# A change to a kernel

A Trainium2 kernel in raw Bass. Each change is traced through the code before it is run; then its result is given, and at the end why.

## The inputs

From the reference program:

~~~python
kernel_name = 'mk_adaln_d1_jaxref_r8_9651f8'
~~~

The reference program's inputs, by name, type and shape:

~~~text
L0_attn_x: float32 [16, 256, 128]
L0_attn_Wq: float32 [128, 128]
L0_attn_bq: float32 [128]
L0_attn_Wk: float32 [128, 128]
L0_attn_bk: float32 [128]
L0_attn_Wv: float32 [128, 128]
L0_attn_bv: float32 [128]
L0_attn_Wo: float32 [128, 128]
L0_attn_bo: float32 [128]
L0_attn_W1: float32 [128, 512]
L0_attn_b1: float32 [512]
L0_attn_W2: float32 [512, 128]
L0_attn_b2: float32 [128]
L0_attn_g1: float32 [128]
L0_attn_beta1: float32 [128]
L0_attn_g2: float32 [128]
L0_attn_beta2: float32 [128]
L0_ffn_W_r: float32 [128, 128]
L0_ffn_W_k: float32 [128, 128]
L0_ffn_W_v: float32 [128, 128]
L0_ffn_mu_r: float32 [128]
L0_ffn_mu_k: float32 [128]
L0_c: float32 [16, 128]
L0_wmod: float32 [128, 768]
~~~

## The kernel

This version passes the check below. Parts that the changes do not touch are left out, as marked.

~~~python
from contextlib import ExitStack
import numpy as np
import concourse.bass as bass
from concourse import mybir
F32 = mybir.dt.float32
BF16 = mybir.dt.bfloat16
ALU = mybir.AluOpType
ACT = mybir.ActivationFunctionType
S, L, D = 16, 256, 128
NC = L // 128
H, DH = 16, 8
FF = 4
EPS_ATTN = 1e-6
EPS_LN = 1e-5
WARM = 8
STEPS_DEEP = 4
G1, BETA1, MU, B1, BQ, B2, G2, BETA2, BO, COLS = (S + i for i in (0, 1, 2, 4, 8, 9, 10, 11, 12, 15))
CA, CB, SA, SB, MOVE, KEEP, FIRST, SABO, KINDS = 0, 1, 2, 3, 4, 6, 8, 10, 11
G_ROW, GB_ROW, GATE_ROW = range(3)
def build(nc, a, out, scratch):
    with ExitStack() as ctx:
        def sb(name, shape, dt=F32):
            return ctx.enter_context(nc.sbuf_tensor(name, shape, dt))
        def sem(name):
            return ctx.enter_context(nc.semaphore(name))
        banks = [ctx.enter_context(nc.psum_tensor(f"bank{i}", [128, 512], F32)) for i in range(8)]
# ... lines 27 to 31 left out
        wrT, wkT, wvT = (mix_w[:, i, :] for i in range(3))
        cols = sb("cols", [128, COLS])
# ... lines 34 to 42 left out
        beta1_b2 = sb("beta1_b2", [128, 1])
# ... lines 44 to 48 left out
        modT = sb("modT", [128, KINDS, S])
# ... lines 50 to 78 left out
        rden = sb("rden", [128, NC, H])
        att = sb("att", [128, NC, D])
        attT = sb("attT", [128, L])
        ny = sb("ny", [128, NC, D])
        x1T = sb("x1T", [128, L])
# ... lines 84 to 86 left out
        x2 = [sb(f"x2_{p}", [128, NC, D]) for p in range(2)]
        n3 = sb("n3", [128, NC, D])
        keepT = sb("keepT", [128, 2, L])
        mixT = sb("mixT", [128, 2, L])
        tanh_r = sb("tanh_r", [128, NC, D])
        relu_k = sb("relu_k", [128, L])
        ksqT = sb("ksqT", [128, L])
        wv_gate = sb("wv_gate", [128, D])
        prod = sb("prod", [128, NC, D])
        out_sb = sb("out_sb", [128, NC, D])
        NORMS = ("n1", "ny", "z", "n3")
# ... lines 98 to 108 left out
        stored = sem("stored")
# ... lines 110 to 119 left out
        (hT_ok, x1T_ok, expk_ok, expq_ok, attT_ok, hida_ok, hidb_ok, keep_ok, a_ok, tanh_ok, reluk_ok, ksq_ok) = map(
            sem, ("hT_ok x1T_ok expk_ok expq_ok attT_ok hida_ok hidb_ok keep_ok a_ok tanh_ok reluk_ok "
                 "ksq_ok").split())
        (n1_ok, ny_ok, n3_ok, k_ok, q_ok, wvm_ok, kvr_ok, den_ok, rden_ok, att_ok, z1_ok, x2_ok, mix_ok,
         prod_ok) = map(sem, ("n1_ok ny_ok n3_ok k_ok q_ok wvm_ok kvr_ok den_ok rden_ok att_ok z1_ok x2_ok mix_ok "
                              "prod_ok").split())
        stats_ok = {n: sem(f"stats_ok_{n}") for n in NORMS}
        mv_ok = {n: sem(f"mv_ok_{n}") for n in NORMS}
        s16_ok, kv_ok, xb_ok, wvg_ok, out_ok, pair_ok = map(sem, "s16_ok kv_ok xb_ok wvg_ok out_ok pair_ok".split())
        vare_ok = {n: sem(f"vare_ok_{n}") for n in NORMS}
        rstd_ok = {n: sem(f"rstd_ok_{n}") for n in NORMS}
        x_dram = a["x"].rearrange("s (c p) d -> p (s c) d", p=128)
        out_dram = out.rearrange("s (c p) d -> s p c d", p=128)
        def chunked(bank):
            return bank[:, 0:NC * D].rearrange("p (c d) -> p c d", c=NC)
        def steps(eng, step):
            for t in range(STEPS_DEEP + 1):
                step(0, t)
            with eng.Fori(STEPS_DEEP // 2, S // 2 - 1) as j:
                for off in (1, 2):
                    step(j, off)
            for t in range(S - 1, S + STEPS_DEEP):
                step(0, t)
        def live(j, off):
            return not isinstance(j, int) or 0 <= off < S
        def draining(j, off):
            return isinstance(j, int) and off >= S
        def hidden_bank(j, off):
            return banks[3] if draining(j, off) else banks[6]
        def need(eng, signal, count, most=S):
            if isinstance(count, int):
                count = min(count, most)
                if count <= 0:
                    return
            eng.wait_ge(signal, count)
        block = ctx.enter_context(nc.Block())
        @block.sync
        def _(sp):
            sp.dma_start(x_all[:, 0:NC, :], x_dram[:, 0:NC, :]).then_inc(x_in[0], 16)
            sp.dma_start(wmod[:, 0:2 * D], a["wmod"][:, 0:2 * D]).then_inc(wmod_loaded[0], 16)
            sp.dma_start(kqvo[:, 0:2, :], a["kqvo"][:, 0:2, :]).then_inc(kq_loaded, 16)
            sp.dma_start(kqvo[:, 2:4, :], a["kqvo"][:, 2:4, :]).then_inc(wvo_loaded, 16)
            sp.dma_start(x_all[:, NC:4 * NC, :], x_dram[:, NC:4 * NC, :]).then_inc(x_in[1], 16)
            sp.dma_start(wmod[:, 2 * D:], a["wmod"][:, 2 * D:]).then_inc(wmod_loaded[1], 16)
            sp.wait_ge(bv_ok, 1)
            sp.dma_start(scratch["bv"], bv_rows[:, :]).then_inc(bv_stored, 16)
            sp.wait_ge(bv_stored, 16)
            def load_bv(j, off):
                if not live(j, off):
                    return
                s, p = 2 * j + off, off % 2
                need(sp, kvr_ok, s - 1)
                sp.dma_start(bv_row[p][:, :], scratch["bv"][bass.ds(s, 1), :].broadcast_to([128, D])).then_inc(bv_in[p], 16)
            def load_gm(j, off):
                if not live(j, off):
                    return
                s, p = 2 * j + off, off % 2
                need(sp, wvg_ok, s - 1)
                sp.dma_start(gm_rows[p][:, :, :],
                             scratch["rows"][bass.ds(s, 1), :, :].broadcast_to([128, 3, D])).then_inc(gm_in[p], 16)
            def store(j, off):
                if not live(j, off):
                    return
                s = 2 * j + off
                need(sp, out_ok, s + 1)
                sp.dma_start(out_dram[bass.ds(s, 1), :, :, :].squeeze(0), out_sb[:, :, :]).then_inc(stored, 16)
            load_bv(0, 0)
            load_bv(0, 1)
            sp.dma_start(w12[:, :, :], a["w12"]).then_inc(w12_loaded, 16)
            sp.dma_start(x_all[:, 4 * NC:, :], x_dram[:, 4 * NC:, :]).then_inc(x_in[2], 16)
            sp.wait_ge(rows_ok, 1)
            sp.dma_start(scratch["rows"], mod_rows[:, :, :]).then_inc(rows_stored, 16)
            sp.wait_ge(rows_stored, 16)
            def step(j, off):
                if not isinstance(j, int) or off > 0:
                    load_bv(j, off + 1)
                load_gm(j, off - 2)
                store(j, off - 4)
            steps(sp, step)
            sp.wait_ge(stored, 16 * S)
        @block.scalar
        def _(act):
            act.dma_start(cols[:, :], a["cols"]).then_inc(cols_loaded, 16)
            act.wait_ge(const_dve, 2)
            nc.scalar.activation(table_load[:, :], neg1[:, :], ACT.Tanh)
            act.dma_start(bias3[:, :], a["bk"].rearrange("(a d) -> a d", a=1).broadcast_to([3, D])).then_inc(bias_loaded, 16)
            act.wait_ge(cols_loaded, 16)
            nc.scalar.activation(tanh_c[:, :], cols[:, 0:S], ACT.Tanh, scale=0.5).then_inc(tanh_c_ok, 1)
            act.dma_start(mix_w[:, :, :], a["mix_w"]).then_inc(mix_loaded, 16)
            act.wait_ge(cols_ok, 1)
            def mod_col(kind, s):
                return modT[:, kind, bass.ds(s, 1)]
            def step(j, off):
                t = 2 * j + off
                sa, sb_, sd, sc = t, t - 1, t - 2, t - 4
                if live(j, off):
                    need(act, y_mm, sa - 1)
                    need(act, hT_mm, sa + 1)
                    nc.scalar.activation(hT[off % 2][:, :], banks[0][:, 0:L], ACT.Identity, scale=mod_col(CA, sa),
                                         bias=mod_col(SABO, sa)).then_inc(hT_ok, 1)
                if live(j, off - 2):
                    need(act, x1T_mm, sd + 1)
                    nc.scalar.activation(x1T[:, :], banks[7][:, 0:L], ACT.Identity, scale=cols[:, G1:G1 + 1],
                                         bias=beta1_b2[:, :]).then_inc(x1T_ok, 1)
                if live(j, off - 4):
                    need(act, mix_ok, sc)
                    need(act, h2T_mm, sc + 1)
                    if isinstance(j, int) and sc == 0:
                        act.wait_ge(shift_cols, 2)
                    nc.scalar.activation(keepT[:, :, 0:1], modT[:, FIRST:FIRST + 2, bass.ds(sc, 1)], ACT.Copy)
                    for i in range(2):
                        last = nc.scalar.activation(keepT[:, i, 1:L], banks[2][:, 0:L - 1], ACT.Identity,
                                                    scale=mod_col(KEEP + i, sc), bias=mod_col(SB, sc))
                    last.then_inc(keep_ok, 1)
                if live(j, off):
                    need(act, k_mm, sa + 1)
                    nc.scalar.activation(exp_k[:, :, :], chunked(banks[4]), ACT.Exp, bias=neg1[:, :]).then_inc(expk_ok, 1)
                    if isinstance(j, int) and t == 0:
                        act.wait_ge(bq_ok, 1)
                    need(act, q_ok, sa)
                    need(act, q_mm, sa + 1)
                    nc.scalar.activation(exp_q[:, :], banks[5][:, 0:L], ACT.Exp, bias=bq_col[:, :])
                    nc.scalar.activation(relu_q[:, :], banks[5][:, 0:L], ACT.Relu, bias=bq_col[:, :]).then_inc(expq_ok, 1)
                if live(j, off - 2):
                    if isinstance(j, int) and sd == 0:
                        act.wait_ge(b1_ok, 1)
                    need(act, w1a_mm, sd + 1)
                    for f in range(2):
                        last = nc.scalar.activation(hid[:, f, :], banks[7][:, f * L:(f + 1) * L], ACT.Relu, bias=b1_cols[:, f:f + 1])
                    last.then_inc(hida_ok, 1)
                if live(j, off - 1):
                    need(act, attT_mm, sb_ + 1)
# ... lines 252 to 258 left out
                if live(j, off):
                    act.wait_ge(wvo_loaded, 16)
                    need(act, kv_mm, sa)
                    nc.scalar.activation(wv_mod[:, :], wv, ACT.Copy, scale=mod_col(CA, sa)).then_inc(wvm_ok, 1)
                    need(act, aks_mm, sa + 1)
                    nc.scalar.activation(a_sb[:, :], banks[3][:, 0:D + 1], ACT.Copy).then_inc(a_ok, 1)
                if live(j, off - 4):
                    need(act, kk_mm, sc + 1)
                    nc.scalar.activation(relu_k[:, :], banks[2][:, 0:L], ACT.Relu).then_inc(reluk_ok, 1)
                    need(act, reluk_ok, sc + 1)
                    nc.scalar.activation(ksqT[:, :], relu_k[:, :], ACT.Square).then_inc(ksq_ok, 1)
                    need(act, prod_ok, sc)
                    need(act, r_mm, sc + 1)
                    nc.scalar.activation(tanh_r[:, :, :], chunked(banks[4]), ACT.Tanh, scale=0.5).then_inc(tanh_ok, 1)
                if isinstance(j, int) and t == 1:
                    act.wait_ge(gates_turned, 1)
                    nc.scalar.activation(mod_rows[:, :, :], banks[2][0:S, D:4 * D].rearrange("p (k d) -> p k d", k=3),
                                         ACT.Copy).then_inc(rows_ok, 1)
            steps(act, step)
        @block.gpsimd
        def _(pool):
            nc.gpsimd.memset(ident[:, :], 0.0).then_inc(const_pool, 1)
            nc.gpsimd.memset(headmask[:, :, :], 1.0).then_inc(const_pool, 1)
            pool.wait_ge(const_pool, 2)
            nc.gpsimd.affine_select(out=ident[:, :], in_=ident[:, :], compare_op=ALU.not_equal, fill=1.0, base=0,
                                    pattern=[[-1, 128]], channel_multiplier=1).then_inc(const_pool, 1)
            nc.gpsimd.affine_select(out=headmask[:, :, :], in_=headmask[:, :, :], compare_op=ALU.is_ge, fill=0.0,
                                    base=0, pattern=[[-DH, H], [0, DH]], channel_multiplier=1).then_inc(const_pool, 1)
            pool.wait_ge(const_pool, 4)
            nc.gpsimd.affine_select(out=headmask[:, :, :], in_=headmask[:, :, :], compare_op=ALU.is_ge, fill=0.0,
                                    base=DH - 1, pattern=[[DH, H], [0, DH]], channel_multiplier=-1).then_inc(const_pool, 1)
            pool.dma_start(bv_in_rows[:, :], a["bv"].rearrange("(a d) -> a d", a=1).broadcast_to([S, D])).then_inc(bv_loaded, 16)
            pool.wait_ge(const_dve, 5)
            def norm_scale(name, count):
                need(pool, mv_ok[name], count)
                nc.gpsimd.tensor_tensor(vare[name][:, :], mv[name][:, :, 1], eps[:, :], ALU.add).then_inc(vare_ok[name], 1)
                need(pool, vare_ok[name], count)
                nc.gpsimd.tensor_tensor(rstd[name][:, :], vare[name][:, :], power[:, :], ALU.pow).then_inc(rstd_ok[name], 1)
            norm_scale("n1", 1)
            def step(j, off):
                t = 2 * j + off
                sa, sb_, sd, sp_, sc = t, t - 1, t - 2, t - 3, t - 4
                if live(j, off + 1):
                    norm_scale("n1", sa + 2)
                if live(j, off - 4):
                    need(pool, v_mm, sc)
                    if isinstance(j, int) and sc == 0:
                        pool.wait_ge(mix_loaded, 16)
                    nc.gpsimd.tensor_tensor(wv_gate[:, :], wvT, gm_rows[off % 2][:, GATE_ROW, :],
                                            ALU.mult).then_inc(wvg_ok, 1)
                if live(j, off):
                    need(pool, aks_mm, sa)
                    need(pool, k_ok, sa + 1)
                    nc.gpsimd.tensor_tensor(k_pair[:, :], k_sb[:, 0, :], k_sb[:, 1, :], ALU.add).then_inc(pair_ok, 1)
                if live(j, off - 3):
                    norm_scale("n3", sp_ + 1)
                if live(j, off):
                    need(pool, a_ok, sa + 1)
                    nc.gpsimd.tensor_tensor(kvs[:, D:D + H], headmask[:, :, 0], ksum.broadcast_to([128, H]),
                                            ALU.mult).then_inc(s16_ok, 1)
                if live(j, off - 1):
                    norm_scale("ny", sb_ + 1)
                if live(j, off):
                    need(pool, kvr_ok, sa + 1)
                    nc.gpsimd.tensor_tensor(kvs[:, 0:D], kv_raw[:, :], headmask[:, :, :].rearrange("p h d -> p (h d)"),
                                            ALU.mult).then_inc(kv_ok, 1)
                if live(j, off - 2):
                    need(pool, x2_ok, sd)
                    need(pool, gm_in[off % 2], 16 * (j + (off - 2) // 2 + 1), 16 * S)
                    nc.gpsimd.tensor_tensor(xb[:, :, :], x_all[:, bass.ds(NC * sd, NC), :],
                                            gm_rows[off % 2][:, GB_ROW:GB_ROW + 1, :].broadcast_to([128, NC, D]),
                                            ALU.add).then_inc(xb_ok, 1)
                    norm_scale("z", sd + 1)
                if live(j, off - 4):
                    need(pool, stored, 16 * sc, 16 * S)
                    need(pool, prod_ok, sc + 1)
                    nc.gpsimd.tensor_tensor(out_sb[:, :, :], x2[off % 2][:, :, :], prod[:, :, :],
                                            ALU.add).then_inc(out_ok, 1)
            steps(pool, step)
        @block.vector
        def _(dve):
            nc.vector.memset(warm[:, :], 1.0).then_inc(warm_ok, 1)
            nc.vector.memset(ones[:, :], 1.0).then_inc(const_dve, 1)
# ... lines 342 to 345 left out
            def norm_stats(name, source):
                for c in range(NC):
                    ins = nc.vector.bn_stats(stats[name][:, c, :], source(c))
                ins.then_inc(stats_ok[name], 1)
            def norm_mv(name, count=None):
                if count is not None:
                    dve.wait_ge(const_dve, 1)
                    need(dve, stats_ok[name], count)
                for c in range(NC):
                    ins = nc.vector.bn_aggr(mv[name][:, c, :], stats[name][:, c, :])
                ins.then_inc(mv_ok[name], 1)
            def normalise(name, dest, source, count, signal):
                need(dve, rstd_ok[name], count)
                for c in range(NC):
                    last = nc.vector.tensor_scalar(dest[:, c, :], source(c), mv[name][:, c, 0:1], rstd[name][:, c:c + 1],
                                                   ALU.subtract, ALU.mult)
                last.then_inc(signal, 1)
            def gate_columns():
                raw = banks[2][:, 2 * S:4 * S].rearrange("p (k s) -> p k s", k=2)
                nc.vector.tensor_scalar(gate_sign[:, :, :], raw, 0.0, 2.0, ALU.is_ge, ALU.mult)
                nc.vector.tensor_scalar(gate_pos[:, :, :], raw, 0.25, None, ALU.max).then_inc(gate_ok, 1)
                dve.wait_ge(gate_ok, 1)
                nc.vector.scalar_tensor_tensor(gate_size[:, :, :], raw, -1.0, gate_pos[:, :, :], ALU.mult,
                                               ALU.max).then_inc(gate_ok, 1)
                dve.wait_ge(gate_ok, 2)
                nc.vector.scalar_tensor_tensor(gates[:, :, :], gate_sign[:, :, :], -1.0, gate_size[:, :, :], ALU.add,
                                               ALU.mult).then_inc(gate_ok, 1)
                dve.wait_ge(gate_ok, 3)
                nc.vector.tensor_scalar(gate_cols[:, G_ROW, :], gates[:, 0, :], cols[:, G2:G2 + 1], None, ALU.mult)
                nc.vector.tensor_scalar(gate_cols[:, GB_ROW, :], gates[:, 0, :], cols[:, BETA2:BETA2 + 1], None, ALU.mult)
                nc.vector.tensor_scalar(gate_cols[:, GATE_ROW, :], gates[:, 1, :], 0.5, None, ALU.mult).then_inc(gate_ok, 1)
            def x_chunk(j, off):
                return lambda c: x_all[:, bass.ds(NC * (2 * j + off) + c, 1), :].squeeze(1)
# ... lines 379 to 381 left out
            dve.wait_ge(tanh_c_ok, 1)
            nc.vector.scalar_tensor_tensor(silu2[:, :], tanh_c[:, :], 1.0, cols[:, 0:S], ALU.add, ALU.mult).then_inc(silu_ok, 1)
            dve.wait_ge(silu_ok, 1)
            nc.vector.tensor_scalar(siluT[:, :], silu2[:, :], 0.5, None, ALU.mult).then_inc(silu_ok, 1)
            dve.wait_ge(const_pool, 3)
            nc.vector.tensor_scalar(part_mask[:, 0:1], ident[0:3, 0:1], 1.0, None, ALU.subtract)
            nc.vector.tensor_scalar(part_mask[:, 1:2], ident[0:3, 2:3], -1.0, None, ALU.mult).then_inc(parts, 1)
            nc.vector.tensor_tensor(beta1_b2[:, :], cols[:, BETA1:BETA1 + 1], cols[:, B2:B2 + 1], ALU.add)
            dve.wait_ge(cols_mm, 1)
            nc.vector.tensor_scalar(modT[:, CA, :], banks[1][:, 0:S], 1.0, None, ALU.add)
            nc.vector.tensor_scalar(modT[:, SABO, :], banks[1][:, S:2 * S], cols[:, BO:BO + 1], None, ALU.add)
            nc.vector.tensor_copy(modT[:, SA, :], banks[1][:, S:2 * S]).then_inc(cols_ok, 1)
            normalise("n1", n1[0], x_chunk(0, 0), 1, n1_ok)
            dve.wait_ge(bias_mm, 1)
            nc.vector.tensor_tensor(bq_col[:, :], cols[:, BQ:BQ + 1], banks[6][:, 0:1], ALU.subtract).then_inc(bq_ok, 1)
            dve.wait_ge(bias_loaded, 16)
            nc.vector.scalar_tensor_tensor(bias_k[:, :], bias3[:, :], 1.0, banks[6][0:3, D:2 * D], ALU.add,
                                           ALU.subtract).then_inc(parts, 1)
            source = bias_k
            for i in range(2):
# ... lines 402 to 405 left out
                nc.vector.scalar_tensor_tensor(dest[:, :], high[i][:, :], part_mask[:, i:i + 1], source[:, :], ALU.mult,
                                               ALU.add).then_inc(parts, 1)
                source = rest
            dve.wait_ge(bv_loaded, 16)
            dve.wait_ge(bv_mm, 1)
            nc.vector.tensor_tensor(bv_rows[:, :], banks[3][0:S, 0:D], bv_in_rows[:, :], ALU.add).then_inc(bv_ok, 1)
            def second_columns():
                dve.wait_ge(cols_mm, 2)
                nc.vector.tensor_scalar(modT[:, CB, :], banks[2][:, 0:S], 1.0, None, ALU.add)
                nc.vector.tensor_copy(modT[:, SB, :], banks[2][:, S:2 * S]).then_inc(cols_ok, 1)
            def shift_columns():
                dve.wait_ge(cols_ok, 2)
                for i in range(2):
                    mu = cols[:, MU + i:MU + i + 1]
                    nc.vector.tensor_scalar(modT[:, FIRST + i, :], modT[:, SB, :], mu, None, ALU.mult)
                    last = nc.vector.tensor_scalar(modT[:, MOVE + i, :], modT[:, CB, :], mu, None, ALU.mult)
                last.then_inc(shift_cols, 1)
                dve.wait_ge(shift_cols, 1)
                nc.vector.tensor_tensor(modT[:, KEEP:KEEP + 2, :], modT[:, CB:CB + 1, :].broadcast_to([128, 2, S]),
                                        modT[:, MOVE:MOVE + 2, :], ALU.subtract).then_inc(shift_cols, 1)
            def step_end(j, off):
                t = 2 * j + off
                sd, sc = t - 2, t - 4
                z = chunked(banks[6])
                if live(j, off - 2):
                    need(dve, z_mm, sd + 1)
                    norm_stats("z", lambda c: z[:, c, :])
                if live(j, off - 4):
                    need(dve, tanh_ok, sc + 1)
                    need(dve, v_mm, sc + 1)
                    nc.vector.scalar_tensor_tensor(prod[:, :, :], tanh_r[:, :, :], 1.0, chunked(banks[5]), ALU.add,
                                                   ALU.mult).then_inc(prod_ok, 1)
                if live(j, off - 2):
                    norm_mv("z", sd + 1)
            def step(j, off):
                t = 2 * j + off
                sa, sb_, sd, sp_, sc = t, t - 1, t - 2, t - 3, t - 4
                u = banks[1][:, 0:NC * (D + H)].rearrange("p (c e) -> p c e", c=NC)
# ... lines 444 to 446 left out
                step_end(j, off - 1)
                def q_elu():
                    need(dve, expq_ok, sa + 1)
                    nc.vector.scalar_tensor_tensor(qT[:, :], exp_q[:, :], 1.0, relu_q[:, :], ALU.min,
                                                   ALU.add).then_inc(q_ok, 1)
                def mix():
                    need(dve, keep_ok, sc + 1)
                    for i in range(2):
                        last = nc.vector.scalar_tensor_tensor(mixT[:, i, :], banks[2][:, 0:L], modT[:, MOVE + i, bass.ds(sc, 1)],
                                                              keepT[:, i, :], ALU.mult, ALU.add)
                    last.then_inc(mix_ok, 1)
                def next_n1():
                    need(dve, aks_mm, sa)
                    normalise("n1", n1[(off + 1) % 2], x_chunk(j, off + 1), sa + 2, n1_ok)
                if live(j, off + 1):
                    if isinstance(j, int) and t in (0, 3):
                        dve.wait_ge(x_in[1 if t == 0 else 2], 16)
                    norm_stats("n1", x_chunk(j, off + 1))
                    need(dve, stats_ok["n1"], sa + 2)
                if live(j, off - 1):
                    need(dve, u_mm, sb_ + 1)
                    nc.vector.tensor_scalar(den[:, :, :], u[:, :, D:D + H], EPS_ATTN, None, ALU.add).then_inc(den_ok, 1)
                if live(j, off + 1):
                    norm_mv("n1")
                if live(j, off - 1):
                    need(dve, den_ok, sb_ + 1)
                    nc.vector.reciprocal(rden[:, :, :], den[:, :, :]).then_inc(rden_ok, 1)
                if draining(j, off):
                    mix()
                if live(j, off - 3):
                    need(dve, rstd_ok["z"], sp_ + 1)
                    for c in range(NC):
                        last = nc.vector.scalar_tensor_tensor(z1[:, c, :], z[:, c, :], mv["z"][:, c, 0:1],
                                                              gm_rows[(off - 3) % 2][:, G_ROW, :], ALU.subtract, ALU.mult)
                    last.then_inc(z1_ok, 1)
                if live(j, off - 1):
                    need(dve, rden_ok, sb_ + 1)
                    for c in range(NC):
                        last = nc.vector.tensor_tensor(att[:, c, :].rearrange("p (h d) -> p h d", h=H),
                                                       u[:, c, 0:D].rearrange("p (h d) -> p h d", h=H),
                                                       rden[:, c, :].unsqueeze(2).broadcast_to([128, H, DH]), ALU.mult)
                    last.then_inc(att_ok, 1)
                if live(j, off):
                    need(dve, expk_ok, sa + 1)
                    nc.vector.scalar_tensor_tensor(k_sb[:, :, :], exp_k[:, :, :], 1.0, chunked(banks[4]), ALU.min,
                                                   ALU.max).then_inc(k_ok, 1)
                if live(j, off - 3):
                    need(dve, xb_ok, sp_ + 1)
# ... lines 495 to 499 left out
                    last.then_inc(x2_ok, 1)
                    need(dve, x2_ok, sp_ + 1)
                    norm_stats("n3", lambda c: x2_p[:, c, :])
                if isinstance(j, int) and t == 1:
                    second_columns()
                    gate_columns()
                if live(j, off - 4) and not draining(j, off):
                    mix()
                if live(j, off - 3):
                    norm_mv("n3", sp_ + 1)
                if isinstance(j, int) and t < 3:
                    q_elu()
                if live(j, off + 1):
# ... lines 513 to 523 left out
                if live(j, off):
# ... lines 525 to 527 left out
                    nc.vector.scalar_tensor_tensor(kv_raw[:, :], bv_row[off % 2][:, :], ksum, banks[3][:, 0:D],
                                                   ALU.mult, ALU.add).then_inc(kvr_ok, 1)
                if live(j, off - 1):
                    normalise("ny", ny, lambda c: y[:, c, :], sb_ + 1, ny_ok)
                if isinstance(j, int) and t == 1:
                    dve.wait_ge(b1_mm, 1)
                    nc.vector.tensor_tensor(b1_cols[:, :], cols[:, B1:B1 + FF], banks[6][:, 0:FF], ALU.subtract).then_inc(b1_ok, 1)
                    shift_columns()
            steps(dve, step)
            step_end(0, S + STEPS_DEEP - 1)
        @block.tensor
        def _(pe):
            pe.wait_ge(warm_ok, 1)
            def keep_warm(count):
                for _ in range(count):
                    nc.tensor.matmul(banks[7][:, 0:128], warm[:, :], warm[:, :], start=True, stop=True)
            keep_warm(WARM)
            def modulation_columns(bank, chunks):
                for i, chunk in enumerate(chunks):
                    last = nc.tensor.matmul(bank[:, i * S:(i + 1) * S], wmod[:, chunk * D:(chunk + 1) * D], siluT[:, :],
                                            start=True, stop=True)
                last.then_inc(cols_mm, 1)
# ... lines 550 to 554 left out
            nc.tensor.matmul(banks[6][:, 0:1], wq, cols[:, BO:BO + 1], start=True, stop=True)
            nc.tensor.matmul(banks[6][0:3, D:2 * D], cols[:, BO:BO + 3], wk, start=True, stop=True).then_inc(bias_mm, 1)
            keep_warm(1)
            def second_modulation():
                pe.wait_ge(wmod_loaded[1], 16)
                modulation_columns(banks[2], (4, 3, 2, 5))
            def turn_gates():
                pe.wait_ge(gate_ok, 4)
                for i in range(3):
                    last = nc.tensor.transpose(banks[2][0:S, (1 + i) * D:(2 + i) * D], gate_cols[:, i, :], ident[:, :])
                last.then_inc(gates_turned, 1)
            def hidden_bias():
                pe.wait_ge(w12_loaded, 16)
                for f in range(FF):
                    last = nc.tensor.matmul(banks[6][:, f:f + 1], w1[:, f * 128:(f + 1) * 128], cols[:, B2:B2 + 1],
                                            start=True, stop=True)
                last.then_inc(b1_mm, 1)
            def bv_product():
                pe.wait_ge(cols_ok, 1)
                pe.wait_ge(wvo_loaded, 16)
                nc.tensor.matmul(banks[3][0:S, 0:D], modT[:, SA, :], wv, start=True, stop=True).then_inc(bv_mm, 1)
            def transpose_in(bank, tile, signal):
                for c in range(NC):
                    last = nc.tensor.transpose(bank[:, c * 128:(c + 1) * 128], tile[:, c, :], ident[:, :])
                last.then_inc(signal, 1)
            def residual_into(bank, tileT, c):
                return nc.tensor.matmul(bank[:, c * D:(c + 1) * D], tileT[:, c * 128:(c + 1) * 128], ident[:, :],
                                        start=(c == 0), stop=False, is_transpose=True)
            def feed_forward_out(f0, f1):
                for f in range(f0, f1):
                    for c in range(NC):
                        last = nc.tensor.matmul(banks[6][:, c * D:(c + 1) * D], hid[:, f, c * 128:(c + 1) * 128], w2[:, f, :],
                                                start=False, stop=(f == FF - 1 and c == NC - 1))
                return last
            def mix_products(j, off):
                sc = 2 * j + off - 4
                if live(j, off - 4):
                    if isinstance(j, int) and sc == 0:
                        pe.wait_ge(mix_loaded, 16)
                    need(pe, mix_ok, sc + 1)
                    nc.tensor.matmul(banks[2][:, 0:L], wkT, mixT[:, 1, :], start=True, stop=True).then_inc(kk_mm, 1)
                    need(pe, k_ok, sc + 5)
                    for c in range(NC):
                        last = nc.tensor.matmul(banks[4][:, c * D:(c + 1) * D], mixT[:, 0, c * 128:(c + 1) * 128], wrT,
                                                start=True, stop=True)
                    last.then_inc(r_mm, 1)
            def step(j, off):
                t = 2 * j + off
                sa, sb_, sd, sc = t, t - 1, t - 2, t - 4
                def hidden_product(f):
                    bank = hidden_bank(j, off) if f >= 2 else banks[7]
                    return nc.tensor.matmul(bank[:, f % 2 * L:(f % 2 + 1) * L], w1[:, f * 128:(f + 1) * 128], x1T[:, :],
                                            start=True, stop=True)
# ... lines 608 to 615 left out
                        second_modulation()
                        keep_warm(1)
                    if isinstance(j, int) and t == 0:
                        bv_product()
                        keep_warm(1)
                        pe.wait_ge(parts, 6)
                if live(j, off - 2):
                    need(pe, ny_ok, sd + 1)
                    need(pe, hida_ok, sd)
                    transpose_in(banks[7], ny, x1T_mm)
                if live(j, off - 4):
                    if isinstance(j, int) and sc == 0:
                        pe.wait_ge(rows_ok, 1)
                    need(pe, n3_ok, sc + 1)
                    need(pe, reluk_ok, sc)
                    transpose_in(banks[2], n3, h2T_mm)
# ... lines 632 to 640 left out
                if live(j, off):
# ... lines 642 to 651 left out
                    need(pe, prod_ok, sa - 4)
                    nc.tensor.matmul(banks[5][:, 0:L], wq, hT[off % 2][:, :], start=True, stop=True).then_inc(q_mm, 1)
                    if isinstance(j, int) and t == 0:
                        keep_warm(1)
# ... lines 656 to 667 left out
                if live(j, off - 1):
                    need(pe, att_ok, sb_ + 1)
                    need(pe, hT_ok, sb_ + 2)
                    transpose_in(banks[0], att, attT_mm)
                if live(j, off - 2):
                    hidden_product(3).then_inc(w1b_mm, 1)
                if draining(j, off):
                    mix_products(j, off)
                if live(j, off):
                    need(pe, k_ok, sa + 1)
                    need(pe, kvr_ok, sa)
                    for c in range(NC):
                        nc.tensor.matmul(banks[3][:, 0:D], n1[off % 2][:, c, :], k_sb[:, c, :], start=(c == 0),
                                         stop=(c == NC - 1))
# ... lines 682 to 688 left out
                if live(j, off):
                    need(pe, pair_ok, sa + 1)
                    nc.tensor.matmul(banks[3][:, D:D + 1], k_pair[:, :], ones[:, :], start=True, stop=True).then_inc(aks_mm, 1)
                    if isinstance(j, int) and t == 0:
                        keep_warm(2)
                if isinstance(j, int) and t == 1:
                    hidden_bias()
                    turn_gates()
                if not draining(j, off):
                    mix_products(j, off)
                if live(j, off - 2):
                    need(pe, hidb_ok, sd + 1)
                    if draining(j, off):
                        need(pe, z1_ok, sd)
                    for c in range(NC):
                        residual_into(banks[6], x1T, c)
                if live(j, off):
                    need(pe, a_ok, sa + 1)
                    need(pe, wvm_ok, sa + 1)
                    nc.tensor.matmul(banks[3][:, 0:D], a_sb[:, 0:D], wv_mod[:, :], start=True, stop=True).then_inc(kv_mm, 1)
                if live(j, off - 2):
                    feed_forward_out(0, 2)
                if live(j, off - 4):
                    need(pe, ksq_ok, sc + 1)
                    need(pe, wvg_ok, sc + 1)
                    need(pe, q_ok, sc + 5)
                    for c in range(NC):
                        last = nc.tensor.matmul(banks[5][:, c * D:(c + 1) * D], ksqT[:, c * 128:(c + 1) * 128], wv_gate[:, :],
                                                start=True, stop=True)
# ... lines 718 to 721 left out
def kernel(**inputs):
# ... lines 723 to 742 left out
    for name, arr in laid_out.items():
        arr = np.ascontiguousarray(arr)
        arrays[f"in_{name}"] = arr
        aps[name] = nc.dram_tensor(f"in_{name}", arr.shape, mybir.dt.from_np(arr.dtype), kind="ExternalInput").ap()
    out = nc.dram_tensor("out", (S, L, D), F32, kind="ExternalOutput").ap()
    scratch = {"bv": nc.dram_tensor("bv_rows_dram", (S, D), F32, kind="Internal").ap(),
               "rows": nc.dram_tensor("mod_rows_dram", (S, 3, D), F32, kind="Internal").ap()}
# ... lines 750 to 753 left out
~~~

## The check

Each version is built for the chip and then run in the instruction-level simulator with its race detector on. The run must end, and the outputs must be finite and agree with the reference within bounds. A version can fail by a data race, a semaphore race, a deadlock, NaN or inf, wrong values, a read of memory that it has not written, or a refusal by the build. The simulator fills memory that was never written with NaN and refuses most reads of bytes that still belong to an earlier tile. The race detector takes semaphore waits and drains, with what follows from them, as order. Queue order serves between TensorE's matmuls and transposes, except in the row-tile case below; on another engine it does not order a compute instruction's write after an earlier compute instruction's read, whatever the distance. It also counts as data races, when nothing orders them, two engines on one PSUM bank and 32-partition quadrant, reads included; two matmuls from different row tiles of one tiling mode into one bank and quadrant; and two Pool instructions in which different Q7 cores both read or both write the same 16 partitions, the cores being counted from each operand's start partition. A wait on an engine's compute instruction covers its earlier compute instructions. Most reads of SBUF or PSUM bytes last written under another tensor's name are refused, padding included.

## Change 1, to the kernel above

~~~diff
--- before.py
+++ after.py
@@ -125,6 +125,7 @@
                               "prod_ok").split())
         stats_ok = {n: sem(f"stats_ok_{n}") for n in NORMS}
         mv_ok = {n: sem(f"mv_ok_{n}") for n in NORMS}
+        mixk_ok, last_ok = sem("mixk_ok"), sem("last_ok")
         s16_ok, kv_ok, xb_ok, wvg_ok, out_ok, pair_ok = map(sem, "s16_ok kv_ok xb_ok wvg_ok out_ok pair_ok".split())
         vare_ok = {n: sem(f"vare_ok_{n}") for n in NORMS}
         rstd_ok = {n: sem(f"rstd_ok_{n}") for n in NORMS}
@@ -144,6 +145,10 @@
             return not isinstance(j, int) or 0 <= off < S
         def draining(j, off):
             return isinstance(j, int) and off >= S
+        def hoisted(j, off):
+            return isinstance(j, int) and off == S + 1
+        def key_bank(j, off):
+            return banks[1] if isinstance(j, int) and off > S else banks[2]
         def hidden_bank(j, off):
             return banks[3] if draining(j, off) else banks[6]
         def need(eng, signal, count, most=S):
@@ -182,7 +187,10 @@
                     return
                 s = 2 * j + off
                 need(sp, out_ok, s + 1)
-                sp.dma_start(out_dram[bass.ds(s, 1), :, :, :].squeeze(0), out_sb[:, :, :]).then_inc(stored, 16)
+                if isinstance(j, int) and s == S - 1:
+                    sp.dma_start(out_dram[s, :, 0, :], out_sb[:, 0, :]).then_inc(stored, 16)
+                else:
+                    sp.dma_start(out_dram[bass.ds(s, 1), :, :, :].squeeze(0), out_sb[:, :, :]).then_inc(stored, 16)
             load_bv(0, 0)
             load_bv(0, 1)
             sp.dma_start(w12[:, :, :], a["w12"]).then_inc(w12_loaded, 16)
@@ -196,7 +204,7 @@
                 load_gm(j, off - 2)
                 store(j, off - 4)
             steps(sp, step)
-            sp.wait_ge(stored, 16 * S)
+            sp.wait_ge(stored, 16 * (S + 1))
         @block.scalar
         def _(act):
             act.dma_start(cols[:, :], a["cols"]).then_inc(cols_loaded, 16)
@@ -209,6 +217,10 @@
             act.wait_ge(cols_ok, 1)
             def mod_col(kind, s):
                 return modT[:, kind, bass.ds(s, 1)]
+            def take_x1(sd):
+                need(act, x1T_mm, sd + 1)
+                nc.scalar.activation(x1T[:, :], banks[7][:, 0:L], ACT.Identity, scale=cols[:, G1:G1 + 1],
+                                     bias=beta1_b2[:, :]).then_inc(x1T_ok, 1)
             def step(j, off):
                 t = 2 * j + off
                 sa, sb_, sd, sc = t, t - 1, t - 2, t - 4
@@ -217,10 +229,8 @@
                     need(act, hT_mm, sa + 1)
                     nc.scalar.activation(hT[off % 2][:, :], banks[0][:, 0:L], ACT.Identity, scale=mod_col(CA, sa),
                                          bias=mod_col(SABO, sa)).then_inc(hT_ok, 1)
-                if live(j, off - 2):
-                    need(act, x1T_mm, sd + 1)
-                    nc.scalar.activation(x1T[:, :], banks[7][:, 0:L], ACT.Identity, scale=cols[:, G1:G1 + 1],
-                                         bias=beta1_b2[:, :]).then_inc(x1T_ok, 1)
+                if live(j, off - 2) and not hoisted(j, off):
+                    take_x1(sd)
                 if live(j, off - 4):
                     need(act, mix_ok, sc)
                     need(act, h2T_mm, sc + 1)
@@ -264,17 +274,21 @@
                     nc.scalar.activation(a_sb[:, :], banks[3][:, 0:D + 1], ACT.Copy).then_inc(a_ok, 1)
                 if live(j, off - 4):
                     need(act, kk_mm, sc + 1)
-                    nc.scalar.activation(relu_k[:, :], banks[2][:, 0:L], ACT.Relu).then_inc(reluk_ok, 1)
+                    nc.scalar.activation(relu_k[:, :], key_bank(j, off)[:, 0:L], ACT.Relu).then_inc(reluk_ok, 1)
                     need(act, reluk_ok, sc + 1)
                     nc.scalar.activation(ksqT[:, :], relu_k[:, :], ACT.Square).then_inc(ksq_ok, 1)
                     need(act, prod_ok, sc)
                     need(act, r_mm, sc + 1)
                     nc.scalar.activation(tanh_r[:, :, :], chunked(banks[4]), ACT.Tanh, scale=0.5).then_inc(tanh_ok, 1)
+                if hoisted(j, off + 1):
+                    take_x1(sd + 1)
                 if isinstance(j, int) and t == 1:
                     act.wait_ge(gates_turned, 1)
                     nc.scalar.activation(mod_rows[:, :, :], banks[2][0:S, D:4 * D].rearrange("p (k d) -> p k d", k=3),
                                          ACT.Copy).then_inc(rows_ok, 1)
             steps(act, step)
+            act.wait_ge(last_ok, 2)
+            act.dma_start(out_dram[S - 1, :, 1, :], out_sb[:, 1, :]).then_inc(stored, 16)
         @block.gpsimd
         def _(pool):
             nc.gpsimd.memset(ident[:, :], 0.0).then_inc(const_pool, 1)
@@ -332,7 +346,8 @@
                 if live(j, off - 4):
                     need(pool, stored, 16 * sc, 16 * S)
                     need(pool, prod_ok, sc + 1)
-                    nc.gpsimd.tensor_tensor(out_sb[:, :, :], x2[off % 2][:, :, :], prod[:, :, :],
+                    part = slice(0, 1) if isinstance(j, int) and sc == S - 1 else slice(0, NC)
+                    nc.gpsimd.tensor_tensor(out_sb[:, part, :], x2[off % 2][:, part, :], prod[:, part, :],
                                             ALU.add).then_inc(out_ok, 1)
             steps(pool, step)
         @block.vector
@@ -433,8 +448,18 @@
                 if live(j, off - 4):
                     need(dve, tanh_ok, sc + 1)
                     need(dve, v_mm, sc + 1)
-                    nc.vector.scalar_tensor_tensor(prod[:, :, :], tanh_r[:, :, :], 1.0, chunked(banks[5]), ALU.add,
-                                                   ALU.mult).then_inc(prod_ok, 1)
+                    if isinstance(j, int) and sc == S - 1:
+                        dve.wait_ge(out_ok, S - 1)
+                        dve.wait_ge(stored, 16 * (S - 1))
+                        for c, signal in enumerate((prod_ok, last_ok)):
+                            nc.vector.scalar_tensor_tensor(prod[:, c, :], tanh_r[:, c, :], 1.0, banks[5][:, c * D:(c + 1) * D],
+                                                           ALU.add, ALU.mult).then_inc(signal, 1)
+                        dve.wait_ge(last_ok, 1)
+                        nc.vector.tensor_tensor(out_sb[:, 1, :], x2[(S - 1) % 2][:, 1, :], prod[:, 1, :],
+                                                ALU.add).then_inc(last_ok, 1)
+                    else:
+                        nc.vector.scalar_tensor_tensor(prod[:, :, :], tanh_r[:, :, :], 1.0, chunked(banks[5]), ALU.add,
+                                                       ALU.mult).then_inc(prod_ok, 1)
                 if live(j, off - 2):
                     norm_mv("z", sd + 1)
             def step(j, off):
@@ -451,10 +476,16 @@
                                                    ALU.add).then_inc(q_ok, 1)
                 def mix():
                     need(dve, keep_ok, sc + 1)
-                    for i in range(2):
-                        last = nc.vector.scalar_tensor_tensor(mixT[:, i, :], banks[2][:, 0:L], modT[:, MOVE + i, bass.ds(sc, 1)],
-                                                              keepT[:, i, :], ALU.mult, ALU.add)
-                    last.then_inc(mix_ok, 1)
+                    for i, signal in ((1, mixk_ok), (0, mix_ok)):
+                        nc.vector.scalar_tensor_tensor(mixT[:, i, :], banks[2][:, 0:L], modT[:, MOVE + i, bass.ds(sc, 1)],
+                                                       keepT[:, i, :], ALU.mult, ALU.add).then_inc(signal, 1)
+                def attention():
+                    need(dve, rden_ok, sb_ + 1)
+                    for c in range(NC):
+                        last = nc.vector.tensor_tensor(att[:, c, :].rearrange("p (h d) -> p h d", h=H),
+                                                       u[:, c, 0:D].rearrange("p (h d) -> p h d", h=H),
+                                                       rden[:, c, :].unsqueeze(2).broadcast_to([128, H, DH]), ALU.mult)
+                    last.then_inc(att_ok, 1)
                 def next_n1():
                     need(dve, aks_mm, sa)
                     normalise("n1", n1[(off + 1) % 2], x_chunk(j, off + 1), sa + 2, n1_ok)
@@ -471,7 +502,10 @@
                 if live(j, off - 1):
                     need(dve, den_ok, sb_ + 1)
                     nc.vector.reciprocal(rden[:, :, :], den[:, :, :]).then_inc(rden_ok, 1)
-                if draining(j, off):
+                if isinstance(j, int) and t == S:
+                    attention()
+                mix_first = isinstance(j, int) and t in (S, S + 1)
+                if mix_first:
                     mix()
                 if live(j, off - 3):
                     need(dve, rstd_ok["z"], sp_ + 1)
@@ -479,13 +513,8 @@
                         last = nc.vector.scalar_tensor_tensor(z1[:, c, :], z[:, c, :], mv["z"][:, c, 0:1],
                                                               gm_rows[(off - 3) % 2][:, G_ROW, :], ALU.subtract, ALU.mult)
                     last.then_inc(z1_ok, 1)
-                if live(j, off - 1):
-                    need(dve, rden_ok, sb_ + 1)
-                    for c in range(NC):
-                        last = nc.vector.tensor_tensor(att[:, c, :].rearrange("p (h d) -> p h d", h=H),
-                                                       u[:, c, 0:D].rearrange("p (h d) -> p h d", h=H),
-                                                       rden[:, c, :].unsqueeze(2).broadcast_to([128, H, DH]), ALU.mult)
-                    last.then_inc(att_ok, 1)
+                if live(j, off - 1) and not draining(j, off):
+                    attention()
                 if live(j, off):
                     need(dve, expk_ok, sa + 1)
                     nc.vector.scalar_tensor_tensor(k_sb[:, :, :], exp_k[:, :, :], 1.0, chunked(banks[4]), ALU.min,
@@ -503,7 +532,7 @@
                 if isinstance(j, int) and t == 1:
                     second_columns()
                     gate_columns()
-                if live(j, off - 4) and not draining(j, off):
+                if live(j, off - 4) and not mix_first:
                     mix()
                 if live(j, off - 3):
                     norm_mv("n3", sp_ + 1)
@@ -591,13 +620,21 @@
                 if live(j, off - 4):
                     if isinstance(j, int) and sc == 0:
                         pe.wait_ge(mix_loaded, 16)
+                    if key_bank(j, off) is banks[2]:
+                        need(pe, mix_ok, sc + 1)
+                    else:
+                        need(pe, mixk_ok, sc + 1)
+                    nc.tensor.matmul(key_bank(j, off)[:, 0:L], wkT, mixT[:, 1, :], start=True, stop=True).then_inc(kk_mm, 1)
                     need(pe, mix_ok, sc + 1)
-                    nc.tensor.matmul(banks[2][:, 0:L], wkT, mixT[:, 1, :], start=True, stop=True).then_inc(kk_mm, 1)
                     need(pe, k_ok, sc + 5)
                     for c in range(NC):
                         last = nc.tensor.matmul(banks[4][:, c * D:(c + 1) * D], mixT[:, 0, c * 128:(c + 1) * 128], wrT,
                                                 start=True, stop=True)
                     last.then_inc(r_mm, 1)
+            def turn_ny(sd):
+                need(pe, ny_ok, sd + 1)
+                need(pe, hida_ok, sd)
+                transpose_in(banks[7], ny, x1T_mm)
             def step(j, off):
                 t = 2 * j + off
                 sa, sb_, sd, sc = t, t - 1, t - 2, t - 4
@@ -619,10 +656,8 @@
                         bv_product()
                         keep_warm(1)
                         pe.wait_ge(parts, 6)
-                if live(j, off - 2):
-                    need(pe, ny_ok, sd + 1)
-                    need(pe, hida_ok, sd)
-                    transpose_in(banks[7], ny, x1T_mm)
+                if live(j, off - 2) and not hoisted(j, off):
+                    turn_ny(sd)
                 if live(j, off - 4):
                     if isinstance(j, int) and sc == 0:
                         pe.wait_ge(rows_ok, 1)
@@ -671,8 +706,6 @@
                     transpose_in(banks[0], att, attT_mm)
                 if live(j, off - 2):
                     hidden_product(3).then_inc(w1b_mm, 1)
-                if draining(j, off):
-                    mix_products(j, off)
                 if live(j, off):
                     need(pe, k_ok, sa + 1)
                     need(pe, kvr_ok, sa)
@@ -694,8 +727,7 @@
                 if isinstance(j, int) and t == 1:
                     hidden_bias()
                     turn_gates()
-                if not draining(j, off):
-                    mix_products(j, off)
+                mix_products(j, off)
                 if live(j, off - 2):
                     need(pe, hidb_ok, sd + 1)
                     if draining(j, off):
@@ -708,6 +740,8 @@
                     nc.tensor.matmul(banks[3][:, 0:D], a_sb[:, 0:D], wv_mod[:, :], start=True, stop=True).then_inc(kv_mm, 1)
                 if live(j, off - 2):
                     feed_forward_out(0, 2)
+                if hoisted(j, off + 1):
+                    turn_ny(sd + 1)
                 if live(j, off - 4):
                     need(pe, ksq_ok, sc + 1)
                     need(pe, wvg_ok, sc + 1)
~~~

### Trace

1. Hunks in order.
- New semaphores `mixk_ok`, `last_ok`.
- `hoisted` (static `off == 17`); `key_bank` (bank 1 at t = 17, 18, 19, else bank 2).
- SP: store of s = 15 carries chunk 0 only; final wait `stored` ≥ 272.
- ACT: `take_x1` (bank 7 → `x1T`); the copy for sd = 15 moves to the end of t = 16; `relu_k` reads `key_bank`; a closing DMA of `out_sb[:, 1, :]` after `last_ok` 2, incrementing `stored`.
- Pool: the last add covers chunk 0 only.
- DVE `step_end`: for sc = 15, `prod` in two halves, and DVE writes `out_sb[:, 1, :]`.
- DVE `mix`: i = 1 first (`mixk_ok`), then i = 0 (`mix_ok`); `attention` moves ahead at t = 16; `mix` early only at t = 16, 17.
- PE: key matmul into `key_bank`; `turn_ny(15)` moves into t = 16 after `feed_forward_out(0, 2)`; `mix_products` always at the late place.

Partly left out: parts of the ACT, DVE and PE `step` (the `u` and `y` products, the bank of `y`, the `x2` write, the end of the PE step).

2. `stored` counts. Store s waits `out_ok` s+1; the Pool add for sc waits `stored` ≥ 16·sc. Stores 0..14 therefore run one at a time: 16, 32, …, 240. Can another increment meet a wait on 240 early? SP's store 15 needs `out_ok` 16, which follows Pool's own wait on 240 and `prod_ok` 16, which follows `dve.wait_ge(stored, 16 * (S - 1))`. ACT's DMA needs `last_ok` 2, also after that DVE wait. Only store 14 can bring the count to 240. The last two DMAs are in flight together on one semaphore; the Trainium skill, "DMA: Bandwidth & Descriptors", warns that an intermediate count then proves nothing. The only later wait is 272 = 240 + 16 + 16, which needs both in full.

3. Last output, data. `prod[:, c, :]` is rewritten after Pool's read for sc = 14: `dve.wait_ge(out_ok, S - 1)`. `out_sb[:, 1, :]` is rewritten after store 14 read it: the wait on 240. DVE's read of `prod[:, 1, :]` follows `dve.wait_ge(last_ok, 1)`. `x2[1]` holds sequence 15, the same buffer as Pool's `x2[19 % 2]`, and DVE waited `x2_ok` 16 at t = 18. Pool touches chunk 0 after `prod_ok` 16, DVE chunk 1: disjoint bytes. The two DMAs are [128, 128] each, into disjoint rows of `out`. Each `scalar_tensor_tensor` has one PSUM input, bank 5, behind `v_mm` 16. Progress: `out_ok` 15 needs `prod_ok` 15, given by `step_end(18)` at the start of DVE t = 19, so both new DVE waits are met.

4. Hoisted `turn_ny(15)`. It waits `ny_ok` 16 and `hida_ok` 15. Bank 7's last reader is ACT's `hid` Relu for sd = 14, which raises `hida_ok` to 15 in t = 16. The open accumulation is in bank 6; the transposes write bank 7, and the Trainium skill, "PSUM — Partial Sum Buffer", limits the clearing of written-bits to the output's own bank. The sum for `z` is untouched.

5. Does `ny_ok` 16 depend on PE work queued behind `turn_ny`? DVE t = 16 waits: `z_mm` 14, `tanh_ok` 12, `v_mm` 12 (all from t = 15), `u_mm` 16, `keep_ok` 13, `rstd_ok["z"]` 14 and `xb_ok` 14 (Pool t = 15), then `rstd_ok["ny"]` 16. Pool t = 16 reaches `norm_scale("ny", 16)` after `v_mm` 12 and `mv_ok["n3"]` 14; its wait on `prod_ok` 13 comes later. Behind `turn_ny` the printed code has the `v` product; DVE consumes `v_mm` 13 and `z_mm` 15 only in `step_end(16)`, at t = 17. The `y` product is not printed. No printed wait forms a cycle.

6. Hoisted `take_x1(15)`. It overwrites `x1T`, read by PE at t = 16 in `hidden_product` and `residual_into`. Both are issued before `turn_ny`, and `need(act, x1T_mm, 16)` waits on the later transpose, which covers them. On ACT it follows the Tanh (`prod_ok` 12, `r_mm` 13); `r_mm` 13 comes from `mix_products`, ahead of `turn_ny`. `ksq_ok` 13, which PE needs next, is raised before ACT blocks. Counts stay at 16 for `x1T_mm` and `x1T_ok`, since t = 17 skips both. The remaining t = 17 ACT instructions keep their own waits (`mix_ok`, `h2T_mm`, `w1a_mm`, `kk_mm`).

7. Bank 1 as key bank. At t = 17, could DVE still read `u`? Its last reads are `den` and `attention` for sb_ = 15; PE passed `need(pe, att_ok, 16)` at t = 16. Should `y` share that bank, `normalise("ny", …)` is its last read and PE passed `ny_ok` 16 in `turn_ny`. At t = 18 and 19 the earlier reader is ACT's Relu of the previous step: `need(pe, reluk_ok, sc)` with sc = 14, 15 stands before the `h2T` transposes, earlier in the same PE step. ACT reads after `kk_mm` 14, 15, 16. The matmul has `start=True`, 256 columns.

8. Bank 2 with the weaker wait. Earlier, `reluk_ok` sc implied `mix_ok` sc through `kk_mm`; from t = 17 it implies only `mixk_ok`. Can the t = 18 transposes hit bank 2 while the i = 0 mix of t = 17 reads it? PE executes the added `need(pe, mix_ok, sc + 1)` = 14 directly after the key matmul at t = 17, before the `r` products; likewise 15 at t = 18. That line orders it. While DVE still reads bank 2, the key matmul writes bank 1: different banks. For t ≤ 16 the key matmul still waits `mix_ok`, now on the second of the two instructions, covering both.

9. `mixT` and `keepT`. `mix` waits `keep_ok` sc+1, which follows `h2T_mm` sc+1 and so covers PE's previous reads of `mixT`. ACT's rewrite of `keepT` waits `mix_ok` sc. `mixk_ok` rises once per sequence, loop trips included (sc = 1..10 in five trips), reaching 14 at t = 17 and 16 at t = 19, as PE expects. `mix` runs once per step: early at 16, 17, late otherwise.

10. Reordering in the drain. t = 16: DVE gives `att_ok` 16, then `mix_ok` 13, then `z1_ok` 14; PE consumes them in that order. ACT's order (keep, `hida`, `attT`, then Relu on `kk_mm`) fits the late `mix_products`. `attention` still waits `rden_ok` 16 and runs once. t = 18: `z1` needs `rstd_ok["z"]` 16 from Pool t = 17, which precedes Pool's `prod_ok` 14 wait; `mix` follows. Bank 4: the `r` product follows `mix_ok` ← `keep_ok`, later on ACT than the previous Tanh. Bank 5: the `v` product follows the same `mix_ok`, which comes after the `prod` read in `step_end`.

11. Weighing. No printed line gives a race, a cycle or a miscount. The riskiest new access is the rewrite of bank 2 after a key matmul gated only by `mixk_ok`, closed by the added `need(pe, mix_ok, sc + 1)`; next is `stored` shared by two queues, closed by the DVE wait on 240 and the final wait on 272. The residual risk lies there and in the unprinted `y` block. The version should pass.

Verdict before the run: it passes the check (chance of passing: 80 in 100).

### Result

The version passed the check.

## Why change 1 passed

A near version failed with a data race:

~~~text
PsumBankConflict: PSUM bank conflict (core 0): DVE READ(bank2) and the earlier Activation READ(bank2) both use PSUM bank 2, partitions 0-31, and nothing orders them: the earlier instruction is Activation instruction #275 and engine DVE is only synchronized with Activation instructions through #274.
Prior Instruction I-504 : ACT Activation out=[dt.float32@keepT_set+1:[[512, 128], [1, 255]]] in=[dt.float32@bank2_set:[[512, 128], [1, 255]], dt.float32@modT_set+61:[[176, 128], [1, 1]], dt.float32@modT_set+109:[[176, 128], [1, 1]], 0] func=ActivationFunctionType.Identity  update:S[keep_ok]++1
[cut]
~~~

From that version to this one:

~~~diff
--- before.py
+++ after.py
@@ -126,5 +126,5 @@
         stats_ok = {n: sem(f"stats_ok_{n}") for n in NORMS}
         mv_ok = {n: sem(f"mv_ok_{n}") for n in NORMS}
-        keepk_ok, mixk_ok, last_ok = map(sem, ("keepk_ok", "mixk_ok", "last_ok"))
+        mixk_ok, last_ok = sem("mixk_ok"), sem("last_ok")
         s16_ok, kv_ok, xb_ok, wvg_ok, out_ok, pair_ok = map(sem, "s16_ok kv_ok xb_ok wvg_ok out_ok pair_ok".split())
         vare_ok = {n: sem(f"vare_ok_{n}") for n in NORMS}
@@ -238,7 +238,8 @@
                         act.wait_ge(shift_cols, 2)
                     nc.scalar.activation(keepT[:, :, 0:1], modT[:, FIRST:FIRST + 2, bass.ds(sc, 1)], ACT.Copy)
-                    for i, signal in ((1, keepk_ok), (0, keep_ok)):
-                        nc.scalar.activation(keepT[:, i, 1:L], banks[2][:, 0:L - 1], ACT.Identity, scale=mod_col(KEEP + i, sc),
-                                             bias=mod_col(SB, sc)).then_inc(signal, 1)
+                    for i in range(2):
+                        last = nc.scalar.activation(keepT[:, i, 1:L], banks[2][:, 0:L - 1], ACT.Identity,
+                                                    scale=mod_col(KEEP + i, sc), bias=mod_col(SB, sc))
+                    last.then_inc(keep_ok, 1)
                 if live(j, off):
                     need(act, k_mm, sa + 1)
@@ -475,9 +476,6 @@
                                                    ALU.add).then_inc(q_ok, 1)
                 def mix():
-                    for i, kept, signal in ((1, keepk_ok, mixk_ok), (0, keep_ok, mix_ok)):
-                        if i == 0 or key_bank(j, off) is not banks[2]:
-                            need(dve, kept, sc + 1)
-                        elif i == 1:
-                            need(dve, keep_ok, sc + 1)
+                    need(dve, keep_ok, sc + 1)
+                    for i, signal in ((1, mixk_ok), (0, mix_ok)):
                         nc.vector.scalar_tensor_tensor(mixT[:, i, :], banks[2][:, 0:L], modT[:, MOVE + i, bass.ds(sc, 1)],
                                                        keepT[:, i, :], ALU.mult, ALU.add).then_inc(signal, 1)
~~~

It holds because bank 2 has one user at a time in the drain. ACT reads `banks[2][:, 0:L - 1]` twice for `keepT`, DVE reads `banks[2][:, 0:L]` twice in `mix`, then PE overwrites it. The change splits the end of `mix` into `mixk_ok` and `mix_ok`, but keeps `need(dve, keep_ok, sc + 1)` ahead of both DVE reads, and `last.then_inc(keep_ok, 1)` stands on the second ACT read, covering the first. The original passing kernel has the same two lines.

The near version split the ACT side too. At t = 17, 18 and 19, where `key_bank(j, off) is not banks[2]`, the i = 1 mix waited only `keepk_ok`, while ACT's i = 0 activation was still reading bank 2. The message names that activation: output `keepT_set+1`, `update:S[keep_ok]++1`, instruction #275, with DVE synchronized only through #274. The DVE instruction is cut from the message; the operands `modT_set+109` (`KEEP`, 6·16 + 13) and `modT_set+61` (`SB`, 3·16 + 13) give sc = 13, t = 17, and at that step the only DVE read of bank 2 that does not wait `keep_ok` is the i = 1 `scalar_tensor_tensor`.

The rule is in the message and in the Trainium skill, "PSUM — Partial Sum Buffer": two engines on one bank and quadrant collide even when both only read, so the near version risks wrong data on a chip (not run). On the PE side, the `need(pe, mix_ok, sc + 1)` that now stands after the key matmul keeps the next transposes off bank 2 until DVE finishes.

The trace in hindsight. Steps 8 and 2 carried the verdict, though the near version does not differ in their lines: the `mix_ok` wait after the key matmul (14 at t = 17, 15 at t = 18) and `stored` at 240, then 240 + 16 + 16 = 272. Step 9 quoted the `keep_ok` wait but used it only for `mixT`; the read-against-read conflict on bank 2, which the near version met, was not tested. Steps 3, 5, 7 and 10 rested partly on left-out lines (the `x2` write, the `y` product and its bank, the `z_mm`, `v_mm` and `attT` lines). The pass settles those doubts for the simulator: no cycle through the `y` block and no reported race on bank 1. A chip was not run.

To carry over. When one completion semaphore is split in two so that a consumer starts earlier, list every engine that still touches the same PSUM bank and quadrant, readers included. If the consumer itself touches that bank and quadrant, its waits must cover the other engine's last access there before its own, not only the SBUF tile being consumed.
